# A change to a kernel

A Trainium2 kernel in raw Bass. Each change is traced through the code before it is run; then its result is given, and at the end why.

## The inputs

From the reference program:

~~~python
kernel_name = 'mk_sandwich_d1_jaxref_r4_185ccd'
_drawn_inputs = setup_inputs
def setup_inputs(seed: int=0):
    np.random.seed(seed)
    _w = jnp.asarray
    def _L0_attn_setup():
        import jax, jax.numpy as jnp
        import numpy as np
        EMBED = 1024
        HEADS = 16
        HEAD_DIM = EMBED // HEADS
        ROT = 64
        B, S = (1, 512)
        MASK_VAL = -1000000000.0
        def _rotate_every_two(x):
            r = jnp.stack((x[..., 1::2], x[..., ::2]), axis=-1)
            return r.reshape(x.shape)
        def _fixed_pos_embedding(seq_len, rot_dim):
            inv_freq = 1.0 / 10000.0 ** (jnp.arange(0, rot_dim, 2, dtype=jnp.float32) / rot_dim)
            t = jnp.arange(seq_len, dtype=jnp.float32)
            sinusoid = jnp.einsum('i,j->ij', t, inv_freq)
            return (jnp.sin(sinusoid), jnp.cos(sinusoid))
        def _apply_rotary(x, sin, cos):
            sin = jnp.repeat(sin[None, :, None, :], 2, axis=3)
            cos = jnp.repeat(cos[None, :, None, :], 2, axis=3)
            return x * cos + _rotate_every_two(x) * sin
        key = jax.random.key(seed)
        ks = jax.random.split(key, 5)
        sc = 0.02
        return {'hidden_states': jax.random.normal(ks[0], (B, S, EMBED), jnp.float32), 'Wq': jax.random.normal(ks[1], (EMBED, EMBED), jnp.float32) * sc, 'Wk': jax.random.normal(ks[2], (EMBED, EMBED), jnp.float32) * sc, 'Wv': jax.random.normal(ks[3], (EMBED, EMBED), jnp.float32) * sc, 'Wo': jax.random.normal(ks[4], (EMBED, EMBED), jnp.float32) * sc}
    _L0_attn_in = _L0_attn_setup()
    def _L0_ffn_setup():
        import jax, jax.numpy as jnp
        import numpy as np
        ALPHA = 32
        R = 16
        SCALING = ALPHA / R
        key = jax.random.key(seed)
        k1, k2, k3, k4 = jax.random.split(key, 4)
        B_, S, D = (4, 512, 1024)
        H, r, O = (8, R, 1024)
        x = jax.random.normal(k1, (B_, S, D), dtype=jnp.float32)
        A = jax.random.normal(k2, (H, r, D), dtype=jnp.float32) * 0.02
        Bm = jax.random.normal(k3, (H, O, r), dtype=jnp.float32) * 0.02
        Wr = jax.random.normal(k4, (H, D), dtype=jnp.float32) * 0.02
        br = jnp.zeros((H,), dtype=jnp.float32)
        return {'x': x, 'A': A, 'B': Bm, 'Wr': Wr, 'br': br}
    _L0_ffn_in = _L0_ffn_setup()
    _d = {'L0_attn_hidden_states': _L0_attn_in['hidden_states'], 'L0_attn_Wq': _L0_attn_in['Wq'], 'L0_attn_Wk': _L0_attn_in['Wk'], 'L0_attn_Wv': _L0_attn_in['Wv'], 'L0_attn_Wo': _L0_attn_in['Wo'], 'L0_ffn_A': _L0_ffn_in['A'], 'L0_ffn_B': _L0_ffn_in['B'], 'L0_ffn_Wr': _L0_ffn_in['Wr'], 'L0_ffn_br': _L0_ffn_in['br']}
    _x0 = _d['L0_attn_hidden_states']
    _d['L0_attn_hidden_states'] = jax.random.normal(jax.random.fold_in(jax.random.key(seed), 1), (4, 512, 1024), dtype=_x0.dtype)
    del _x0
    return _d
def setup_inputs(seed=0):
    import zlib
    import numpy as np
    out = dict(_drawn_inputs(seed))
    spreads = {'L0_ffn_br': (0.0, 0.1)}
    factors = {}
    for name, (base, spread) in spreads.items():
        noise = np.random.default_rng([zlib.crc32(name.encode()), seed]).standard_normal(out[name].shape)
        drawn = base * np.exp(spread * noise) if base else spread * noise
        out[name] = jnp.asarray(drawn.astype(out[name].dtype))
    for name, factor in factors.items():
        out[name] = (out[name] * factor).astype(out[name].dtype)
    return out
~~~

## The kernel

This version passes the check below. Parts that the changes do not touch are left out, as marked.

~~~python
from contextlib import ExitStack
import concourse.bass as bass
from concourse import mybir
F32 = mybir.dt.float32
F32R = mybir.dt.float32r
ALU = mybir.AluOpType
ACT = mybir.ActivationFunctionType
AX = mybir.AxisListType
P = 128
EMBED = 1024
SEQ = 512
BATCHES = 4
HEADS = 16
DH = EMBED // HEADS
TOKENS = BATCHES * SEQ
KC = EMBED // P
PAIRS = HEADS // 2
QT = SEQ // P
STEPS = 2 * QT
HALVES = 2
UNITS = PAIRS * BATCHES
UPH = UNITS // HALVES
GROUP_MM = 3 * KC
MM_STEP = 3 * GROUP_MM // STEPS
TILES = TOKENS // P
EXPERTS = 8
RANK = 16
HR = EXPERTS * RANK
LOGITS = EXPERTS
WLT = 384
LN_STEPS = 5
ARW = HR + LOGITS
SCORE_SCALE = float(EXPERTS) * (32.0 / RANK)
EPS = 1e-5
MASKED = -1e30
SOFT = 0.5 * DH ** -0.5
CHUNKS = 8
Y_FIRST = (((0, 0), (0, 1), (0, 2)), ((0, 3), (0, 4)), ((1, 0), (1, 1)), ((1, 2), (1, 3)), ((1, 4), (0, 5)),
           ((1, 5),), ((0, 6), (1, 6)), ((0, 7), (1, 7)))
Y_SECOND = ((0, 1), (2, 3, 4), (5, 6, 7))
WO_EARLY = UPH - 2
WO_SLOT = STEPS * (UNITS - 2)
WO_AT = {STEPS * WO_EARLY + 4: 0} | {WO_SLOT + s: c for s, c in ((4, 1), (9, 2), (10, 3), (12, 4), (13, 5), (16, 6), (17, 7))}
WO_POOL_AT = {STEPS * WO_EARLY + 6: 0} | {WO_SLOT + s: c for s, c in ((6, 1), (9, 2), (10, 3), (13, 4), (16, 5), (17, 6), (18, 7))}
EARLY = TILES // 2
AHEAD = EARLY // 2
PART = KC // 2
HOLD_AT = (4, 7)
X_BANKS = (4, 5, 6, 7, 2, 3)
def sandwich_kernel(nc, x, wqkv, wo, ar, bt, br, cos, sin, scratch, out):
    with ExitStack() as ctx:
        def sb(stack, name, shape, dt=F32):
            return stack.enter_context(nc.sbuf_tensor(name, shape, dt))
        def sem(name):
            return ctx.enter_context(nc.semaphore(name))
        bank = [ctx.enter_context(nc.psum_tensor(f"bank{i}", [P, 512], F32)) for i in range(8)]
        grp_ps = bank[0:2]
        sc_ps = bank[2:4]
        pt_ps = bank[4:6]
        o_ps = bank[6]
        tr_ps = bank[7]
        y_ps = [grp_ps, sc_ps]
        sL = ExitStack()
        sb(sL, "below", [P, 8192])
# ... lines 65 to 75 left out
        xT_hold = [nc.dram_tensor(f"xT_hold_{n}", (P, KC, 2 * SEQ), F32, kind="Internal").ap() for n in ("hi", "lo")]
        sA = ExitStack()
        xin = sb(sA, "xin", [P, 2, EMBED])
        xn = sb(sA, "xn", [P, 2, EMBED])
        sA.close()
        wo_own_hi = sb(ctx, "wo_own_hi", [P, 2, EMBED], F32R)
        wo_own_lo = sb(ctx, "wo_own_lo", [P, 2, EMBED], F32R)
        wo_hi = [wo_own_hi[:, c, :] for c in range(2)] + [big_hi[:, EMBED * c:EMBED * c + EMBED] for c in range(KC - 2)]
        wo_raw = [xn[:, c, :] for c in range(2)] + [land[:, EMBED * c:EMBED * c + EMBED] for c in range(KC - 2)]
        wo_lo = [wo_own_lo[:, c, :] for c in range(2)] + [big_lo[:, EMBED * c:EMBED * c + EMBED] for c in range(KC - 2)]
        oT = w_raw[:, 0:2, :].rearrange("p i (c t) -> p i c t", c=KC)
        ident = sb(ctx, "ident", [P, P])
        stats = sb(ctx, "stats", [P, 2, 6])
        mv = sb(ctx, "mv", [P, 2])
        hv = sb(ctx, "hv", [P, 1])
        eps = sb(ctx, "eps", [P, 1])
        nm0 = sb(ctx, "nm0", [P, 1])
        lnv = sb(ctx, "lnv", [P, 1])
        r0 = sb(ctx, "r0", [P, 1])
        rr = sb(ctx, "rr", [P, 1])
        rstd = sb(ctx, "rstd", [P, 1])
        nmr = sb(ctx, "nmr", [P, 1])
        rs1 = sb(ctx, "rs1", [P, 1])
        nm1 = sb(ctx, "nm1", [P, 2])
        rs2 = sb(ctx, "rs2", [P, 1])
        nm2 = sb(ctx, "nm2", [P, 1])
        nm3 = sb(ctx, "nm3", [P, 1])
        rstd_last = sb(ctx, "rstd_last", [P, 1])
        nmr_last = sb(ctx, "nmr_last", [P, 1])
        sB = ExitStack()
        q_hl = sb(sB, "q_hl", [P, 2, 2, SEQ], F32R)
        k_all = sb(sB, "k_all", [P, 2, 2, 2, SEQ], F32R)
        k_hh, k_lo = k_all[:, 0, :, :, :], k_all[:, 1, :, :, :]
        w_sum = sb(sB, "w_sum", [P, EMBED])
        rope = sb(sB, "rope", [P, SEQ])
        rot = sb(sB, "rot", [P, SEQ])
        mask = sb(sB, "mask", [P, SEQ])
        v_hl = sb(sB, "v_hl", [P, 2, QT, 2, 2 * DH], F32R)
        raw = sb(sB, "raw", [P, SEQ])
        sign = sb(sB, "sign", [P, 1])
        prob = sb(sB, "prob", [P, 4, SEQ])
        pT_hi = sb(sB, "pT_hi", [P, 2, QT, SEQ], F32R)
        pT_lo = sb(sB, "pT_lo", [P, 2, QT, SEQ], F32R)
        nmax = sb(sB, "nmax", [P, 4])
        rsum = sb(sB, "rsum", [P, 4])
        rinv = sb(sB, "rinv", [P, 4])
        o_low = sb(sB, "o_low", [DH, SEQ])
        o_sum = sb(sB, "o_sum", [DH, 2, SEQ])
        low_masked = sb(sB, "low_masked", [P, P])
        hold_hi = xin[:, 1, :].rearrange("p (c t) -> p c t", c=KC)
        hold_lo = xn[:, 1, :].rearrange("p (c t) -> p c t", c=KC)
        sB.close()
        sC = ExitStack()
        xres = land[:, EMBED * (KC - 2):EMBED * KC].rearrange("p (i n) -> p i n", i=2)
        bt_raw = w_raw[:, 2, :]
        bt_hi = w_hi[:, 2, :]
        bt_lo = w_lo[:, 2, :]
        x1 = sb(sC, "x1", [P, 2, EMBED])
        x1_last = sb(sC, "x1_last", [P, EMBED])
        ar_raw = sb(sC, "ar_raw", [P, KC, ARW])
        br_sb = sb(sC, "br_sb", [P, ARW])
        ar_hl = sb(sC, "ar_hl", [P, KC, 2 * ARW], F32R)
        ar_hi = ar_hl[:, :, 0:ARW]
        ar_lo = ar_hl[:, :, ARW:2 * ARW]
        x2T_hi = sb(sC, "x2T_hi", [P, KC, P], F32R)
        x2T_lo = sb(sC, "x2T_lo", [P, KC, P], F32R)
        ones = sb(sC, "ones", [P, P])
        ar_four = sb(sC, "ar_four", [P, 4, ARW])
        ar_sum = sb(sC, "ar_sum", [P, ARW])
        col_sum = sb(sC, "col_sum", [P, ARW])
        base = sb(sC, "base", [P, ARW])
        low_lo = sb(sC, "low_lo", [P, ARW])
        low = sb(sC, "low", [P, ARW])
        lmax = sb(sC, "lmax", [P, 1])
        lexp = sb(sC, "lexp", [P, LOGITS])
        lsum = sb(sC, "lsum", [P, 1])
        linv = sb(sC, "linv", [P, 1])
        score = sb(sC, "score", [P, LOGITS])
        wlow = sb(sC, "wlow", [P, HR])
        wlT_hi = sb(sC, "wlT_hi", [P, P], F32R)
        wlT_lo = sb(sC, "wlT_lo", [P, P], F32R)
        res = sb(sC, "res", [P, 2, EMBED])
        x1_shifted = sb(sC, "x1_shifted", [P, EMBED])
        sC.close()
        tables_in = sem("tables_in")
        x_in = [sem(f"x_in{i}") for i in range(4)]
        w_in = [sem(f"w_in{m}") for m in range(3)]
        consts = sem("consts")
        eps_set = sem("eps_set")
        k_zeroed = sem("k_zeroed")
        ln_stat = sem("ln_stat")
        ln_dve = sem("ln_dve")
        ln_act = sem("ln_act")
        normed = sem("normed")
        warm_set = sem("warm_set")
# ... lines 171 to 187 left out
        neg_done = sem("neg_done")
        low_added = sem("low_added")
        exp_done = sem("exp_done")
        inv_done = sem("inv_done")
# ... lines 192 to 247 left out
        def late(count, first):
            return not isinstance(count, int) or count >= first
        def real(u):
            return not isinstance(u, int) or 0 <= u < UNITS
        def trailing(u, s, lag):
            at = s - lag
            a, q = u - 1 + at // STEPS, at % STEPS
            return a, q, STEPS * a + q
        def x_fill(batch, c):
            return CHUNKS * batch + c
        def x_count(u, half, ahead):
            if ahead:
                return 2 * CHUNKS + 2 * (u - 2)
            return 2 * CHUNKS if half == 0 and isinstance(u, int) and u < 2 else 4 * CHUNKS
        def v_fill(u, half, ahead):
            return u - 1 + x_count(u, half, ahead)
        def x_chunks(u, s):
            return ([], [0, 1], [], [2, 3], [4, 5], [6, 7], [], [])[s] if isinstance(u, int) and u == 0 else []
        def prepares(u, ahead):
            return u == 1 if isinstance(u, int) and u < 2 else ahead and not (isinstance(u, int) and u == 2 * AHEAD + 1)
        def ahead_tile(u):
            return u + EARLY - 2
        def x_buffer(n):
            if not isinstance(n, int) or n >= EARLY:
                return xin[:, 0, :], x_in[0], 16 * (n - EARLY // 2 - 1)
            if n % 4 in (2, 3):
                return prob[:, 2 * (n % 4) - 4:2 * (n % 4) - 2, :].rearrange("p a b -> p (a b)"), x_in[n % 4], 16 * (n // 4) + 16
            return xin[:, n % 4, :], x_in[n % 4], 16 * (n // 4) + 16
        def x_bank(batch, c):
            return bank[X_BANKS[x_fill(batch, c) % len(X_BANKS)]]
# ... lines 278 to 294 left out
        def final(t):
            return isinstance(t, int) and t == TILES - 1
        def half(k):
            return slice(512 * k, 512 * k + 512)
        def x2_bank(t, k):
            if isinstance(t, int) and t == 0 and k == 1:
                return pt_ps[0]
            return grp_ps[0] if final(t) and k == 1 else tr_ps
        def x1_of(t, i):
            return x1_last if final(t) else x1[:, i, :]
        def mixed_by(t):
            return TILES + t + 1
        def e_bank(t, k):
            return sc_ps[k] if final(t) else pt_ps[k]
        def tiled(t):
            return not isinstance(t, int) or 0 <= t < TILES
        def ln_first(t):
            return TILES + 3 * t - 1 if late(t, 2) else TILES + 2 * t
        def ln_second(t):
            return ln_first(t) + 1
        def ln_third(t):
            return 4 * TILES - 1 if isinstance(t, int) and t == TILES - 1 else TILES + 3 * t + 4
        @block.sync
        def _(sp):
            def load_x(n):
                if not isinstance(n, int) or n >= EARLY:
                    sp.wait_ge(normed, n)
                elif n >= 4:
                    sp.wait_ge(normed, n - 3)
                dst, loaded, _ = x_buffer(n)
                sp.dma_start(dst, x[bass.ds(n * P, P), :]).then_inc(loaded, 16)
            def hold_x(n, kept_before):
                sp.wait_ge(tr_lo, kept_before + 2)
                for kept, staged in zip(xT_hold, (hold_hi, hold_lo)):
                    sp.dma_start(kept[:, :, bass.ds((n - EARLY) * P, P)], staged).then_inc(held, 16)
            def load_xT(b):
                sp.wait_ge(held, 32 * EARLY + 32)
                sp.wait_ge(grp_done, 3 * (UPH - 2 + b) + 3)
                for i in range(2):
                    for kept, xT in zip(xT_hold, (xT_hi, xT_lo)):
                        sp.dma_start(xT[:, b, PART * i:PART * i + PART, :].bitcast(F32), kept[:, PART * i:PART * i + PART, SEQ * b:SEQ * b + SEQ]
                                     ).then_inc(xT_in[2 * b + i], 16)
            def load_w(m, n, pair):
                if late(n, 1) and m < 2:
                    sp.wait_ge(w_sum_done[m], n)
                elif late(n, 1):
                    sp.wait_ge(w_hi_done[m], n)
                    sp.wait_ge(w_lo_done[m], n)
                sp.dma_start(w_raw[:, m, :], wqkv[m, pair, :, :]).then_inc(w_in[m], 16)
            def store_o(u, pair, b, half, h):
                if real(u):
                    sp.wait_ge(osum_done, 2 * u + h + 1)
                    batch = 2 * half + b
                    sp.dma_start(scratch[2 * pair + h, :, batch * SEQ:(batch + 1) * SEQ],
                                 o_sum[:, h, :]).then_inc(o_out[h], 16)
            def load_wo(c):
                if c == 0:
                    sp.wait_ge(held, 32 * EARLY + 32)
                    sp.wait_ge(normed, TILES)
                elif c == 2:
                    sp.wait_ge(grp_done, 3 * (UNITS - 1))
                elif c == 6:
                    sp.wait_ge(grp_done, 3 * UNITS)
                sp.dma_start(wo_raw[c], wo[c * P:(c + 1) * P, :]).then_inc(wo_in[c], 16)
            def load_oT(t, i):
                if late(t, 2):
                    sp.wait_ge(oT_lo_done, t - 1)
                sp.dma_start(oT[:, i, :, :],
                             scratch.rearrange("(c h) d t -> (h d) c t", h=2)[:, :, bass.ds(t * P, P)]
                             ).then_inc(oT_in[i], 16)
            def load_xres(t, i):
                if late(t, 2):
                    sp.wait_ge(x1_done, t - 1)
                sp.dma_start(xres[:, i, :], x[bass.ds(t * P, P), :]).then_inc(xres_in[i], 16)
# ... lines 369 to 458 left out
        def _(pool):
            pool.memset(eps[:, :], EPS).then_inc(eps_set, 1)
            pool.memset(ident[:, :], 0.0).then_inc(consts, 1)
            pool.memset(mask[:, :], 0.0).then_inc(consts, 1)
            pool.wait_ge(consts, 2)
            pool.affine_select(out=ident[:, :], in_=ident[:, :], compare_op=ALU.not_equal, fill=1.0,
                               base=0, pattern=[[-1, P]], channel_multiplier=1).then_inc(consts, 1)
            diag = mask[:, SEQ - P:SEQ]
            pool.affine_select(out=diag, in_=diag, compare_op=ALU.is_ge, fill=MASKED,
                               base=0, pattern=[[-1, P]], channel_multiplier=1).then_inc(consts, 1)
            def divide(u, s):
                a, q, g = trailing(u, s, 1)
                if real(a):
                    pool.wait_ge(inv_done, g + 1)
                    pool.sem_inc(gate_pool, 1)
                    p = prob[:, q % 4, 0:P * (q % QT + 1)]
                    pool.tensor_scalar(p, p, rinv[:, q % 4:q % 4 + 1], 1.0, ALU.mult, ALU.mult
                                       ).then_inc(prob_done, 1)
            def w_pairs(m, n):
                pool.wait_ge(w_in[m], 16 * n + 16)
                if m == 1:
                    pool.wait_ge(w_lo_done[0], n + 1)
                elif late(n, 1):
                    pool.wait_ge(w_lo_done[1], n)
                even, odd = w_raw[:, m, 0:EMBED:2], w_raw[:, m, 1:EMBED:2]
                pool.tensor_tensor(w_sum[:, 0:EMBED:2], even, odd, ALU.add)
                pool.tensor_tensor(w_sum[:, 1:EMBED:2], even, odd, ALU.subtract).then_inc(w_sum_done[m], 1)
            def w_low(m, n):
                pool.wait_ge(w_hi_done[m], n + 1)
                src = w_sum[:, :] if m < 2 else w_raw[:, m, :]
                pool.tensor_tensor(w_lo[:, m, :], src, w_hi[:, m, :].bitcast(F32), ALU.subtract
                                   ).then_inc(w_lo_done[m], 1)
# ... lines 491 to 517 left out
            def chunk_sums():
                pool.wait_ge(ffn_in, 32)
                pool.tensor_tensor(ar_four[:, :, :], ar_raw[:, 0:4, :], ar_raw[:, 4:8, :], ALU.add).then_inc(chunk_sum, 1)
                pool.wait_ge(chunk_sum, 1)
                pool.tensor_tensor(ar_four[:, 0:2, :], ar_four[:, 0:2, :], ar_four[:, 2:4, :], ALU.add).then_inc(chunk_sum, 1)
                pool.wait_ge(chunk_sum, 2)
                pool.tensor_tensor(ar_sum[:, :], ar_four[:, 0, :], ar_four[:, 1, :], ALU.add).then_inc(chunk_sum, 1)
            def wo_low(c):
                if c == 4:
                    pool.wait_ge(qk_lo_done, 4 * (UNITS - 1) + 2)
                pool.wait_ge(wo_hi_done, c + 1)
                pool.tensor_tensor(wo_lo[c], wo_raw[c], wo_hi[c].bitcast(F32), ALU.subtract
                                   ).then_inc(wo_lo_done, 1)
            def oT_low(t, i, c0=0, c1=KC):
                pool.wait_ge(oT_hi_done, t + 1)
                low = pool.tensor_tensor(oT_lo[:, i, c0:c1, :], oT[:, i, c0:c1, :], oT_hi[:, i, c0:c1, :].bitcast(F32),
                                         ALU.subtract)
                if c1 == KC:
                    low.then_inc(oT_lo_done, 1)
            run_slots(pool, slot)
            def mixed(t, i):
                pool.wait_ge(normed, mixed_by(t))
                pool.tensor_tensor(res[:, i, :], res[:, i, :], x1[:, i, :], ALU.add).then_inc(res_done, 1)
            def turn(t, i):
                if not final(t):
                    oT_low(t + 1, 1 - i)
                mixed(t - 2, i)
# ... lines 545 to 552 left out
            pool.wait_ge(before_norm, 1)
            pool.tensor_tensor(res[:, 0, half(0)], res[:, 0, half(0)], x1[:, 0, half(0)], ALU.add).then_inc(before_add, 1)
            pool.wait_ge(normed, mixed_by(TILES - 2))
            pool.tensor_tensor(res[:, 0, half(1)], res[:, 0, half(1)], x1[:, 0, half(1)], ALU.add).then_inc(res_done, 1)
        @block.scalar
        def _(act):
            def ln_start(n):
                act.wait_ge(ln_stat, 3 * n + 3)
                act.activation(lnv[:, :], mv[:, 1:2], ACT.Ln, bias=eps[:, 0:1]).then_inc(ln_act, 1)
                act.wait_ge(ln_act, 2 * n + 1)
                act.activation(r0[:, :], lnv[:, :], ACT.Exp, scale=-0.5).then_inc(ln_act, 1)
            def normal(dst, src, of_tile=(nmr, rstd)):
                return act.activation(dst, src, ACT.Identity, bias=of_tile[0][:, 0:1], scale=of_tile[1][:, 0:1])
            def x_normal(n):
                act.wait_ge(ln_dve, LN_STEPS * (n + 1))
                if isinstance(n, int) and 2 <= n < EARLY:
                    act.wait_ge(tr_done, x_fill((n - 2) // 4, 2 * ((n - 2) % 4) + 1) + 1)
                normal(xn[:, n % 2 if isinstance(n, int) and n < EARLY else 0, :], x_buffer(n)[0]).then_inc(normed, 1)
            def x_chunk(batch, c):
                act.wait_ge(tr_done, x_fill(batch, c) + 1)
                dst = xT_hi[:, batch % 2, 4 * (c % 2):4 * (c % 2) + 4, P * (c // 2):P * (c // 2) + P]
                act.activation(dst, x_bank(batch, c)[:, :].rearrange("p (c t) -> p c t", c=4), ACT.Copy).then_inc(tr_hi, 1)
            def hold_chunk(u, c, fill):
                act.wait_ge(tr_done, fill + c + 2)
                if c == 0:
                    act.wait_ge(held, 32 * (u - 1))
                act.activation(hold_hi[:, PART * c:PART * c + PART, :].bitcast(F32R),
                               tr_ps[:, :].rearrange("p (c t) -> p c t", c=PART), ACT.Copy).then_inc(tr_hi, 1)
            def w_high(m, n):
                if m < 2:
                    act.wait_ge(w_sum_done[m], n + 1)
                else:
                    act.wait_ge(w_in[m], 16 * n + 16)
                if late(n, 1):
                    act.wait_ge(grp_done, 6 * n - 2 + m)
                act.activation(w_hi[:, m, :], w_sum[:, :] if m < 2 else w_raw[:, m, :], ACT.Copy).then_inc(w_hi_done[m], 1)
            def exponent(u, s):
                a, q, g = trailing(u, s, 1)
                if real(a):
                    n = P * (q % QT + 1)
                    act.wait_ge(neg_done, g + 1)
                    act.activation(prob[:, q % 4, 0:n], prob[:, q % 4, 0:n], ACT.Exp, scale=-1.0,
                                   bias=nmax[:, q % 4:q % 4 + 1], accum_out=rsum[:, q % 4:q % 4 + 1]
                                   ).then_inc(exp_done, 1)
            def pt_high(u, s):
                a, q, g = trailing(u, s, 3)
                if real(a):
                    i, h = q % QT, q // QT
                    act.wait_ge(t_done, g + 1)
                    if late(a, 1):
                        act.wait_ge(pv_done, 2 * a + h - 1)
                    act.activation(pT_hi[:, h, 0:i + 1, P * i:P * i + P],
                                   pt_ps[q % 2][:, 0:P * (i + 1)].rearrange("p (j t) -> p j t", j=i + 1),
                                   ACT.Copy).then_inc(pt_hi_done, 1)
            def q_high(u, b):
                act.wait_ge(rot_done, 2 * u + 1)
                if late(u, 2):
                    act.wait_ge(s_done, STEPS * (u - 1))
                for h in range(2):
                    own = slice(DH * h, DH * h + DH)
                    act.activation(q_hl[own, b, h, :], rot[own, :], ACT.Copy).then_inc(qk_hi_done, 1)
            def k_high(u, b, h):
                own, other = slice(DH * h, DH * h + DH), slice(DH * (1 - h), DH * (1 - h) + DH)
                act.wait_ge(rot_done, 2 * u + 2)
                act.activation(k_hh[other, b, h, :], rot[own, :], ACT.Copy)
                act.activation(k_hh[own, b, h, :], rot[own, :], ACT.Copy).then_inc(qk_hi_done, 1)
            def v_raw(u, b):
                act.wait_ge(grp_done, 3 * u + 3)
                act.activation(raw[:, :], grp_ps[b][:, :], ACT.Copy).then_inc(v_read, 1)
            def v_high(u, b, fill):
                act.wait_ge(tr_done, fill + 1)
                if late(u, 2):
                    act.wait_ge(pv_done, 2 * (u - 1))
                act.activation(v_hl[:, b, :, :, 0:DH].rearrange("p j h d -> p (j h) d"),
                               tr_ps[:, :].rearrange("p (j d) -> p j d", d=DH), ACT.Copy).then_inc(v_hi_done, 1)
            def o_lower(a, h):
                n = 2 * a + h
                act.wait_ge(pv_done, n + 1)
                if late(n, 1):
                    act.wait_ge(osum_done, n)
                act.activation(o_low[:, :], o_ps[DH:2 * DH, :], ACT.Copy).then_inc(olow_done, 1)
            def first_slot():
                x_chunk(1, 0)
                x_chunk(1, 1)
                ln_start(6)
                x_normal(6)
                ln_start(7)
                q_high(0, 0)
                x_normal(7)
                for c in range(2, CHUNKS):
                    x_chunk(1, c)
                k_high(0, 0, 0)
                k_high(0, 0, 1)
# ... lines 646 to 704 left out
            def wo_high(c):
                act.wait_ge(wo_in[c], 16)
                act.activation(wo_hi[c], wo_raw[c], ACT.Copy).then_inc(wo_hi_done, 1)
            def oT_high(t, i, count):
                act.wait_ge(oT_in[i], count)
                if late(t, 2):
                    act.wait_ge(y_done, t - 1)
                act.activation(oT_hi[:, i, :, :], oT[:, i, :, :], ACT.Copy).then_inc(oT_hi_done, 1)
            act.wait_ge(eps_set, 1)
            act.preload_act_table_set("natural_log_exp_and_others")
            act.wait_ge(x_in[0], 16)
            act.activation(q_hl[:, 0, 0, :], xin[:, 0, 0:SEQ], ACT.Copy).then_inc(warm_set, 1)
            ln_start(0)
            x_normal(0)
# ... lines 719 to 738 left out
            def x2T_high(t, k):
                act.wait_ge(x2t_done, 2 * t + k + 1)
                if late(t, 1) and k == 0:
                    act.wait_ge(low_done, t)
                act.activation(x2T_hi[:, 4 * k:4 * k + 4, :], x2_bank(t, k)[:, :].rearrange("p (c t) -> p c t", c=4),
                               ACT.Copy).then_inc(x2T_hi_done, 1)
            def shift(dst):
                return act.activation(dst, dst, ACT.Identity, bias=nmr_last[:, 0:1], scale=1.0)
# ... lines 747 to 762 left out
            def logits_exp(t):
                act.wait_ge(soft_dve, 5 * t + 3)
                act.activation(lexp[:, :], low[:, HR:ARW], ACT.Exp, bias=lmax[:, 0:1],
                               accum_out=lsum[:, 0:1]).then_inc(soft_exp, 1)
            def wlT_high(t):
                act.wait_ge(wlt_done, t + 1)
                if late(t, 1):
                    act.wait_ge(e_done, t)
                act.activation(wlT_hi[:, :], o_ps[:, WLT:WLT + P], ACT.Copy).then_inc(wlT_hi_done, 1)
# ... lines 772 to 816 left out
        def _(dve):
            def ln_stats(src):
                dve.bn_stats(stats[:, 0, :], src[0]).then_inc(ln_stat, 1)
                dve.bn_stats(stats[:, 1, :], src[1]).then_inc(ln_stat, 1)
            def ln_variance(n):
                dve.wait_ge(ln_stat, 3 * n + 2)
                dve.sem_inc(gate_dve, 1)
                dve.bn_aggr(mv[:, :], stats[:, :, :].rearrange("p a b -> p (a b)")).then_inc(ln_stat, 1)
                dve.wait_ge(ln_stat, 3 * n + 3)
                dve.tensor_scalar(hv[:, :], mv[:, 1:2], EPS, -0.5, ALU.add, ALU.mult).then_inc(ln_dve, 1)
            def ln_scale(n, over=rstd, shift=nmr, read_by=None):
                dve.wait_ge(ln_act, 2 * n + 2)
                dve.wait_ge(ln_dve, LN_STEPS * n + 1)
                dve.tensor_scalar(rr[:, :], r0[:, :], hv[:, 0:1], r0[:, 0:1], ALU.mult, ALU.mult).then_inc(ln_dve, 1)
                dve.tensor_scalar(nm0[:, :], mv[:, 0:1], r0[:, 0:1], -1.0, ALU.mult, ALU.mult).then_inc(ln_dve, 1)
                if read_by is not None:
                    dve.wait_ge(normed, read_by)
                dve.wait_ge(ln_dve, LN_STEPS * n + 2)
                dve.tensor_scalar(over[:, :], rr[:, :], 1.5, r0[:, 0:1], ALU.add, ALU.mult).then_inc(ln_dve, 1)
                dve.wait_ge(ln_dve, LN_STEPS * n + 3)
                dve.tensor_scalar(shift[:, 0:1], rr[:, :], 1.5, nm0[:, 0:1], ALU.add, ALU.mult).then_inc(ln_dve, 1)
            def x_scale(n):
                ln_scale(n, rstd, nmr, n if late(n, 1) else None)
            def x_stats(n):
                tile, loaded, count = x_buffer(n)
                dve.wait_ge(loaded, count)
                ln_stats([tile[:, 0:512], tile[:, 512:1024]])
            def x_half(n, k):
                tile, loaded, count = x_buffer(n)
                dve.wait_ge(loaded, count)
                dve.bn_stats(stats[:, k, :], tile[:, 512 * k:512 * k + 512]).then_inc(ln_stat, 1)
            def x_variance(n):
                x_stats(n)
                ln_variance(n)
            def x_chunk(batch, c):
                dve.wait_ge(tr_hi, x_fill(batch, c) + 1)
                at = (slice(None), batch % 2, slice(4 * (c % 2), 4 * (c % 2) + 4),
                      slice(P * (c // 2), P * (c // 2) + P))
                dve.tensor_tensor(xT_lo[at], x_bank(batch, c)[:, :].rearrange("p (c t) -> p c t", c=4),
                                  xT_hi[at].bitcast(F32), ALU.subtract).then_inc(tr_lo, 1)
            def hold_chunk(u, c, half, ahead):
                dve.wait_ge(tr_hi, x_count(u, half, ahead) + c + 1)
                if c == 0:
                    dve.wait_ge(held, 32 * (u - 1))
                at = (slice(None), slice(PART * c, PART * c + PART), slice(None))
                dve.tensor_tensor(hold_lo[at].bitcast(F32R), tr_ps[:, :].rearrange("p (c t) -> p c t", c=PART),
                                  hold_hi[at], ALU.subtract).then_inc(tr_lo, 1)
            def negate(u, s):
                a, q, g = trailing(u, s, 1)
                if real(a):
                    n = P * (q % QT + 1)
                    dve.wait_ge(s_done, g + 1)
                    if late(g, 4):
                        dve.wait_ge(t_done, g - 3)
                    dve.sem_inc(gate_dve, 1)
                    added = mask[:, SEQ - n:SEQ]
                    if q % QT == 0:
                        added = low_masked[:, :]
                        dve.tensor_tensor(added, sc_ps[0][:, P:2 * P], mask[:, SEQ - P:SEQ], ALU.add).then_inc(low_added, 1)
                        dve.wait_ge(low_added, 2 * a + q // QT + 1)
                        dve.sem_inc(gate_dve, 1)
                    dve.tensor_tensor_reduce(prob[:, q % 4, 0:n], sc_ps[q % 2][:, 0:n], added,
                                             -SOFT, 3e38, ALU.add, ALU.min, nmax[:, q % 4:q % 4 + 1]
                                             ).then_inc(neg_done, 1)
            def invert(u, s):
                a, q, g = trailing(u, s, 1)
                if real(a):
                    dve.wait_ge(exp_done, g + 1)
                    if late(g, 4):
                        dve.wait_ge(prob_done, g - 3)
                    dve.reciprocal(rinv[:, q % 4:q % 4 + 1], rsum[:, q % 4:q % 4 + 1]).then_inc(inv_done, 1)
            def pt_low(u, s):
                a, q, g = trailing(u, s, 3)
                if real(a):
                    i, h = q % QT, q // QT
                    dve.wait_ge(pt_hi_done, g + 1)
                    at = (slice(None), h, slice(0, i + 1), slice(P * i, P * i + P))
                    dve.tensor_tensor(pT_lo[at], pt_ps[q % 2][:, 0:P * (i + 1)].rearrange("p (j t) -> p j t", j=i + 1),
                                      pT_hi[at].bitcast(F32), ALU.subtract).then_inc(pt_lo_done, 1)
            def rotate(u, b, k):
                m = 2 * u + k
                dve.wait_ge(grp_done, 3 * u + k + 1)
                if late(m, 1):
                    dve.wait_ge(qk_hi_done, 4 * u + 2 * k)
                    dve.wait_ge(qk_lo_done, 4 * u + 2 * k)
                dve.tensor_tensor(rot[:, :], grp_ps[(b + k) % 2][:, :], rope[:, :], ALU.mult).then_inc(rot_done, 1)
            def q_low(u, b, h):
                own, other = slice(DH * h, DH * h + DH), slice(DH * (1 - h), DH * (1 - h) + DH)
                dve.wait_ge(qk_hi_done, 4 * u + 1 + h)
                dve.tensor_tensor(q_hl[other, b, h, :], rot[own, :], q_hl[own, b, h, :].bitcast(F32),
                                  ALU.subtract).then_inc(qk_lo_done, 1)
            def k_low(u, b, h):
                own = slice(DH * h, DH * h + DH)
                dve.wait_ge(qk_hi_done, 4 * u + 3 + h)
                dve.tensor_tensor(k_lo[own, b, h, :], rot[own, :], k_hh[own, b, h, :].bitcast(F32), ALU.subtract
                                  ).then_inc(qk_lo_done, 1)
            def v_low(u, b):
                dve.wait_ge(v_hi_done, u + 1)
                dve.tensor_tensor(v_hl[:, b, :, :, DH:2 * DH].rearrange("p j h d -> p (j h) d"),
                                  tr_ps[:, :].rearrange("p (j d) -> p j d", d=DH),
                                  v_hl[:, b, :, :, 0:DH].rearrange("p j h d -> p (j h) d").bitcast(F32),
                                  ALU.subtract).then_inc(v_lo_done, 1)
            def o_add(a, h):
                dve.wait_ge(olow_done, 2 * a + h + 1)
                if late(a, 1):
                    dve.wait_ge(o_out[h], 16 * a)
                dve.tensor_tensor(o_sum[:, h, :], o_ps[0:DH, :], o_low[:, :], ALU.add).then_inc(osum_done, 1)
            def first_slot():
                x_half(6, 1)
# ... lines 926 to 990 left out
            def half_stats(k, src):
                dve.bn_stats(stats[:, k, :], src).then_inc(ln_stat, 1)
            def y_scale(t, i):
                ln_scale(ln_first(t), rs1, nm1[:, i:i + 1])
            def x1_half_sum(t, i, k):
                if k == 0:
                    dve.wait_ge(ln_dve, LN_STEPS * (ln_first(t) + 1))
                    dve.wait_ge(xres_in[i], 8 * (t - i) + 16)
                    if late(t, 2) and not final(t):
                        dve.wait_ge(res_done, t - 1)
                dve.scalar_tensor_tensor(out=x1_of(t, i)[:, half(k)], in0=y_ps[i][k][:, :], scalar=rs1[:, 0:1],
                                         in1=xres[:, i, half(k)], op0=ALU.mult, op1=ALU.add
                                         ).then_inc((x1_half, x1_done)[k], 1)
            def x1_stats(t, i, k):
                dve.wait_ge((x1_half, x1_done)[k], t + 1)
                half_stats(k, x1_of(t, i)[:, half(k)])
            def x1_scale(t):
                ln_scale(ln_second(t), rs2, nm2)
            def low_base(t):
                dve.wait_ge(ln_dve, LN_STEPS * (ln_second(t) + 1))
                dve.scalar_tensor_tensor(out=base[:, :], in0=col_sum[:, :], scalar=nm2[:, 0:1], in1=br_sb[:, :],
                                         op0=ALU.mult, op1=ALU.add).then_inc(base_done, 1)
            def y_variance(t, i):
                dve.wait_ge(y_done, t + 1)
                ln_stats([y[:, :] for y in y_ps[i]])
                ln_variance(ln_first(t))
            for h in range(2):
                dve.memset(k_lo[DH * (1 - h):DH * (1 - h) + DH, :, h, :].bitcast(F32), 0.0).then_inc(k_zeroed, 1)
            dve.wait_ge(consts, 4)
            dve.tensor_reduce(sign[:, :], ident[:, 1:P:2], AX.X, ALU.add).then_inc(rope_set, 1)
            dve.wait_ge(rope_set, 1)
            dve.tensor_scalar(sign[:, :], sign[:, :], -2.0, 1.0, ALU.mult, ALU.add).then_inc(rope_set, 1)
            def next_variance(n):
                dve.wait_ge(ln_dve, LN_STEPS * n)
                ln_variance(n)
# ... lines 1026 to 1053 left out
            dve.scalar_tensor_tensor(out=rope[:, :], in0=raw[:, :], scalar=sign[:, 0:1], in1=rope[:, :],
                                     op0=ALU.mult, op1=ALU.add).then_inc(rope_set, 1)
            run_slots(dve, slot)
            def e_stats(t, k):
                dve.wait_ge((e0_done, e_done)[k], t + 1)
                half_stats(k, e_bank(t, k)[:, :])
            def e_scale(t, i):
                if final(t):
                    ln_scale(ln_third(t), rstd_last, nmr_last)
                    return
                ln_scale(ln_third(t), rstd, nm3, mixed_by(t - 1))
                dve.wait_ge(ln_dve, LN_STEPS * (ln_third(t) + 1))
                dve.tensor_tensor(nmr[:, :], nm3[:, :], nm1[:, i:i + 1], ALU.add).then_inc(shifted, 1)
            def low_sum(t):
                m = 5 * t
                dve.wait_ge(low_done, t + 1)
                dve.wait_ge(base_done, t + 1)
                dve.scalar_tensor_tensor(out=low_lo[:, :], in0=o_ps[:, ARW:2 * ARW], scalar=rs2[:, 0:1], in1=base[:, :],
                                         op0=ALU.mult, op1=ALU.add).then_inc(soft_dve, 1)
                dve.wait_ge(soft_dve, m + 1)
                dve.scalar_tensor_tensor(out=low[:, :], in0=o_ps[:, 0:ARW], scalar=rs2[:, 0:1], in1=low_lo[:, :],
                                         op0=ALU.mult, op1=ALU.add).then_inc(soft_dve, 1)
                dve.wait_ge(soft_dve, m + 2)
                dve.tensor_reduce(lmax[:, :], low[:, HR:ARW], AX.X, ALU.max, negate=True).then_inc(soft_dve, 1)
# ... lines 1078 to 1091 left out
            def wlT_low(t):
                dve.wait_ge(wlT_hi_done, t + 1)
                dve.tensor_tensor(wlT_lo[:, :], o_ps[:, WLT:WLT + P], wlT_hi[:, :].bitcast(F32), ALU.subtract
                                  ).then_inc(wlT_lo_done, 1)
            def x2T_low(t, k):
                dve.wait_ge(x2T_hi_done, 2 * t + k + 1)
                dve.tensor_tensor(x2T_lo[:, 4 * k:4 * k + 4, :], x2_bank(t, k)[:, :].rearrange("p (c t) -> p c t", c=4),
                                  x2T_hi[:, 4 * k:4 * k + 4, :].bitcast(F32), ALU.subtract).then_inc(x2T_lo_done, 1)
# ... lines 1100 to 1178 left out
            dve.scalar_tensor_tensor(out=res[:, 1, half(1)], in0=e_bank(last, 1)[:, :], scalar=rstd_last[:, 0:1],
                                     in1=x1_shifted[:, half(1)], op0=ALU.mult, op1=ALU.add).then_inc(last_sum, 1)
            dve.wait_ge(last_res, 1)
            dve.tensor_tensor(res[:, 1, half(0)], res[:, 1, half(0)], x1_shifted[:, half(0)], ALU.add).then_inc(last_add, 1)
        @block.tensor
        def _(pe):
            def products(dst, terms, first, last):
                for n, (lhsT, rhs) in enumerate(terms):
                    mm = pe.matmul(dst, lhsT, rhs, start=first and n == 0, stop=last and n == len(terms) - 1)
                return mm
            def x_chunk(batch, c):
                f = x_fill(batch, c)
                pe.wait_ge(normed, 4 * batch + c // 2 + 1)
                reads = f + 1 - len(X_BANKS)
                if reads > 0:
                    pe.wait_ge(tr_hi, reads)
                    pe.wait_ge(tr_lo, reads)
                for k in range(4):
                    col = P * (4 * (c % 2) + k)
                    last = pe.transpose(x_bank(batch, c)[:, P * k:P * k + P], xn[:, c // 2 % 2, col:col + P], ident[:, :])
                last.then_inc(tr_done, 1)
            def warm(count):
                for _ in range(count):
                    pe.matmul(grp_ps[1][:, :], q_hl[:, 0, 0, 0:P], q_hl[:, 0, 0, :], start=True, stop=True)
            def hold_chunk(u, c, half, ahead):
                pe.wait_ge(normed, ahead_tile(u) + 1)
                if c == 0:
                    pe.wait_ge(v_hi_done, u)
                    pe.wait_ge(v_lo_done, u)
                else:
                    pe.wait_ge(tr_hi, x_count(u, half, ahead) + 1)
                    pe.wait_ge(tr_lo, x_count(u, half, ahead) + 1)
                for k in range(PART):
                    col = P * (PART * c + k)
                    last = pe.transpose(tr_ps[:, P * k:P * k + P], xn[:, 0, col:col + P], ident[:, :])
                last.then_inc(tr_done, 1)
            def v_turn(u, turned):
                pe.wait_ge(v_read, u + 1)
                pe.wait_ge(tr_hi, turned)
                pe.wait_ge(tr_lo, turned)
                if late(u, 1):
                    pe.wait_ge(v_hi_done, u)
                    pe.wait_ge(v_lo_done, u)
                for k in range(QT):
                    last = pe.transpose(tr_ps[:, P * k:P * k + P], raw[:, P * k:P * k + P], ident[:, :])
                last.then_inc(tr_done, 1)
            def project(u, b, n, half, first, count, early=False):
                for mm in range(first, first + count):
                    k, at = mm // GROUP_MM, mm % GROUP_MM
                    c, part = at // 3, at % 3
                    if at == 0:
                        pe.wait_ge(w_hi_done[k], n + 1)
                        pe.wait_ge(w_lo_done[k], n + 1)
                        if k == 1 and late(u, 1):
                            pe.wait_ge(v_read, u)
                        elif k == 2 or late(u, 1):
                            pe.wait_ge(rot_done, 2 * u + k // 2)
                        if isinstance(u, int) and u == 0 and k == 0 and early:
                            pe.wait_ge(tr_hi, PART)
                            pe.wait_ge(tr_lo, PART)
                        elif isinstance(u, int) and u in (0, 1) and k == 0:
                            pe.wait_ge(tr_hi, x_fill(b, CHUNKS - 1) + 1)
                            pe.wait_ge(tr_lo, x_fill(b, CHUNKS - 1) + 1)
                    if isinstance(u, int) and u in (UPH, UPH + 1) and k == 0 and part == 0 and c % PART == 0:
                        pe.wait_ge(xT_in[2 * b + c // PART], 32)
                    w = (w_lo if part == 2 else w_hi)[:, k, P * c:P * c + P]
                    xt = (xT_lo if part == 1 else xT_hi)[:, b, c, :]
                    halved = isinstance(u, int) and u == 0 and k == 0
                    cols = slice(0 if not halved or early else SEQ // 2, SEQ // 2 if early else SEQ)
                    done = pe.matmul(grp_ps[(b + k) % 2][:, cols], w, xt[:, cols], start=at == 0, stop=at == GROUP_MM - 1)
                    if at == GROUP_MM - 1 and not early:
                        done.then_inc(grp_done, 1)
            def scores(u, s, b):
                a, q, g = trailing(u, s, 1)
                if real(a):
                    ab = (b + 1 + (s - 1) // STEPS) % 2
                    i, h = q % QT, q // QT
                    if q % QT == 0:
                        pe.wait_ge(qk_lo_done, 4 * a + 3 + h)
                        pe.wait_ge(qk_hi_done, 4 * a + 3 + h)
                    if late(g, 2):
                        pe.wait_ge(neg_done, g - 1)
                    qc, kc = slice(P * i, P * i + P), slice(0, P * i + P)
                    if i == 0:
                        pe.matmul(sc_ps[0][:, 0:2 * P].rearrange("p (a n) -> p a n", a=2), q_hl[:, ab, h, qc],
                                  k_all[:, :, ab, h, kc], start=True, stop=True).then_inc(s_done, 1)
                    else:
                        products(sc_ps[q % 2][:, kc], [(q_hl[:, ab, h, qc], k_hh[:, ab, h, kc]),
                                                       (q_hl[:, ab, h, qc], k_lo[:, ab, h, kc])], True, True
                                 ).then_inc(s_done, 1)
            def turn_probs(u, s):
                a, q, g = trailing(u, s, 3)
                if real(a):
                    pe.wait_ge(prob_done, g + 1)
                    if late(g, 2):
                        pe.wait_ge(pt_hi_done, g - 1)
                        pe.wait_ge(pt_lo_done, g - 1)
                    for j in range(q % QT + 1):
                        last = pe.transpose(pt_ps[q % 2][:, P * j:P * j + P], prob[:, q % 4, P * j:P * j + P],
                                            ident[:, :])
                    last.then_inc(t_done, 1)
            def attend(a, b, h):
                if real(a):
                    g = STEPS * a + QT * h + QT - 1
                    pe.wait_ge(pt_hi_done, g + 1)
                    pe.wait_ge(pt_lo_done, g + 1)
                    if h == 0:
                        pe.wait_ge(v_hi_done, a + 1)
                        pe.wait_ge(v_lo_done, a + 1)
                    if late(2 * a + h, 1):
                        pe.wait_ge(osum_done, 2 * a + h)
                    for j in (0, 1, 3, 2):
                        cols = slice(P * j, SEQ)
                        if j != 2:
                            pe.matmul(o_ps[:, cols], v_hl[:, b, j, h, :], pT_hi[:, h, j, cols], start=j == 0, stop=False)
                        pe.matmul(o_ps[0:DH, cols], v_hl[:, b, j, h, 0:DH], pT_lo[:, h, j, cols], start=False, stop=False)
                        if j == 2:
                            last = pe.matmul(o_ps[:, cols], v_hl[:, b, j, h, :], pT_hi[:, h, j, cols], start=False, stop=True)
                    last.then_inc(pv_done, 1)
            def y_half(t, i, k, c0, c1):
                if k == 0 and c0 == 0 and c1 > c0:
                    if isinstance(t, int) and t == 0:
                        pe.wait_ge(rot_done, 2 * UNITS)
                    pe.wait_ge(oT_hi_done, t + 1)
                    pe.wait_ge(oT_lo_done, t + 1)
                    if isinstance(t, int) and t == 1:
                        pe.wait_ge(neg_done, STEPS * UNITS - 1)
                    if late(t, 2):
                        pe.wait_ge(x1_done, t - 1)
                if isinstance(t, int) and t == 0 and k == 1 and c0 == 0:
                    pe.wait_ge(v_read, UNITS)
# ... lines 1310 to 1328 left out
                    def project_third(k):
                        if real(u):
                            project(u, b, n, half, MM_STEP * s + third * k, third)
# ... lines 1332 to 1378 left out
            def columns():
                pe.wait_ge(ones_set, 1)
                pe.wait_ge(chunk_sum, 3)
                pe.wait_ge(pt_hi_done, STEPS * UNITS)
                pe.wait_ge(pt_lo_done, STEPS * UNITS)
                pe.matmul(pt_ps[1][:, 0:ARW], ones[:, :], ar_sum[:, :], start=True, stop=True).then_inc(col_done, 1)
# ... lines 1385 to 1415 left out
            def experts(t):
                experts_half(t, 0)
                experts_half(t, 1)
            def low_turn(t):
                pe.wait_ge(wlow_done, t + 1)
                pe.transpose(o_ps[:, WLT:WLT + P], wlow[:, :], ident[:, :]).then_inc(wlt_done, 1)
            def keep_warm(count):
                for _ in range(count):
                    pe.matmul(grp_ps[1][:, :], wo_hi[0][:, 0:P], wo_hi[0][:, 0:512], start=True, stop=True)
# ... lines 1425 to 1474 left out
def kernel(L0_attn_hidden_states, L0_attn_Wq, L0_attn_Wk, L0_attn_Wv, L0_attn_Wo, L0_ffn_A, L0_ffn_B, L0_ffn_Wr,
# ... lines 1476 to 1479 left out
    def pair_blocks(w):
        w = np.asarray(w).reshape(KC, P, PAIRS, P)
        return w.transpose(2, 1, 0, 3).reshape(PAIRS, P, KC * P)
# ... lines 1483 to 1486 left out
    br = np.tile(np.asarray(L0_ffn_br)[None, :], (P, 1))
    inv = (np.float32(1.0) / np.float32(10000.0) ** (np.arange(0, DH, 2, dtype=np.float32) / np.float32(DH)))
    angle = np.tile(np.repeat(inv.astype(np.float32), 2), 2)[:, None] * np.arange(SEQ, dtype=np.float32)[None, :]
# ... lines 1490 to 1500 left out
    args = {n: nc.dram_tensor(f"in_{n}", a.shape, F32, kind="ExternalInput").ap() for n, a in arrays.items()}
    scratch = nc.dram_tensor("attention_out", (HEADS, DH, TOKENS), F32, kind="Internal").ap()
    out = nc.dram_tensor("out", (TOKENS, EMBED), F32, kind="ExternalOutput").ap()
    sandwich_kernel(nc, args["x"], args["wqkv"], args["wo"], args["ar"], args["bt"], args["br"], args["cos"],
                    args["sin"], scratch, out)
    r = run_bass_kernel_spmd(nc, [{f"in_{n}": a for n, a in arrays.items()}], core_ids=[0])
    return r.results[0]["out"].reshape(BATCHES, SEQ, EMBED)
~~~

## The check

Each version is built for the chip and then run in the instruction-level simulator with its race detector on. The run must end, and the outputs must be finite and agree with the reference within bounds. A version can fail by a data race, a semaphore race, a deadlock, NaN or inf, wrong values, a read of memory that it has not written, or a refusal by the build. The simulator fills memory that was never written with NaN and refuses most reads of bytes that still belong to an earlier tile.

## Change 1, to the kernel above

~~~diff
--- before.py
+++ after.py
@@ -121,7 +121,6 @@
         rinv = sb(sB, "rinv", [P, 4])
         o_low = sb(sB, "o_low", [DH, SEQ])
         o_sum = sb(sB, "o_sum", [DH, 2, SEQ])
-        low_masked = sb(sB, "low_masked", [P, P])
         hold_hi = xin[:, 1, :].rearrange("p (c t) -> p c t", c=KC)
         hold_lo = xn[:, 1, :].rearrange("p (c t) -> p c t", c=KC)
         sB.close()
@@ -870,10 +869,10 @@
                         dve.wait_ge(t_done, g - 3)
                     dve.sem_inc(gate_dve, 1)
                     added = mask[:, SEQ - n:SEQ]
-                    if q % QT == 0:
-                        added = low_masked[:, :]
-                        dve.tensor_tensor(added, sc_ps[0][:, P:2 * P], mask[:, SEQ - P:SEQ], ALU.add).then_inc(low_added, 1)
-                        dve.wait_ge(low_added, 2 * a + q // QT + 1)
+                    if q % QT < 2:
+                        added = prob[:, q % 4, 2 * P:2 * P + n]
+                        dve.tensor_tensor(added, sc_ps[q % 2][:, n:2 * n], mask[:, SEQ - n:SEQ], ALU.add).then_inc(low_added, 1)
+                        dve.wait_ge(low_added, 4 * a + 2 * (q // QT) + q % QT + 1)
                         dve.sem_inc(gate_dve, 1)
                     dve.tensor_tensor_reduce(prob[:, q % 4, 0:n], sc_ps[q % 2][:, 0:n], added,
                                              -SOFT, 3e38, ALU.add, ALU.min, nmax[:, q % 4:q % 4 + 1]
@@ -1259,8 +1258,8 @@
                     if late(g, 2):
                         pe.wait_ge(neg_done, g - 1)
                     qc, kc = slice(P * i, P * i + P), slice(0, P * i + P)
-                    if i == 0:
-                        pe.matmul(sc_ps[0][:, 0:2 * P].rearrange("p (a n) -> p a n", a=2), q_hl[:, ab, h, qc],
+                    if i < 2:
+                        pe.matmul(sc_ps[q % 2][:, 0:2 * P * (i + 1)].rearrange("p (a n) -> p a n", a=2), q_hl[:, ab, h, qc],
                                   k_all[:, :, ab, h, kc], start=True, stop=True).then_inc(s_done, 1)
                     else:
                         products(sc_ps[q % 2][:, kc], [(q_hl[:, ab, h, qc], k_hh[:, ab, h, kc]),
~~~

### Trace

1. Diff, in order.
 - SBUF: `low_masked` ([P, P], 512 B per partition) leaves sB.
 - DVE `negate`: the branch `q % QT == 0` becomes `q % QT < 2`. Its scratch becomes `prob[:, q % 4, 2P:2P+n]`, its PSUM source `sc_ps[q % 2][:, n:2n]`, its mask `mask[:, SEQ-n:SEQ]`, and the wait on `low_added` becomes `4a + 2(q//QT) + q%QT + 1`. `gate_dve` gains increments.
 - PE `scores`: `i < 2` now uses one matmul into `sc_ps[q % 2][:, 0:2P(i+1)]`, with both halves of `k_all` as moving operand.

2. Removed tile. `low_masked` is the last allocation of sB before `sB.close()`, so no other sB tile moves. `hold_hi` and `hold_lo` are views of `xin` and `xn`. The printed use of the name in `negate` was the one line `added = low_masked[:, :]`, which is replaced. Space only shrinks.

3. Shapes of the new matmul. For i=0, kc is 0:128 and the output is 256 columns, as before, in bank 2 (q=0 and q=4 are both even). For i=1, q is 1 or 5, so the output is `sc_ps[1]`, bank 3, columns 0:512, viewed as [P, 2, 256]. The moving operand `k_all[:, :, ab, h, 0:256]` is [P, 2, 256], 512 elements with partitions in dim 0. The output is 512 × 4 = 2048 B. The Trainium skill's PSUM page allows one matmul up to one bank of 512 fp32, which is exactly met.

4. Does splitting give the right sum? `k_hh` is `k_all[:, 0]` and `k_lo` is `k_all[:, 1]`. Block 0 holds q·k_hh in columns 0:n and block 1 holds q·k_lo in n:2n. The old pair accumulated these two. The scratch is block 1 + mask, and `tensor_tensor_reduce` adds block 0 to it. For i=1, n=256: block 1 is 256:512, and `mask[:, 256:512]` has zeros for 128 columns and then the causal diagonal, the same mask slice the old i=1 path used. The sum is the same up to rounding.

5. Are the k_lo bytes all written? `k_low` writes the own half; the other half is set to zero by the `dve.memset(k_lo[...])` calls. The wait `qk_lo_done >= 4a+3+h` stands at q=0 and q=4 on the same PE queue, before i=1. The old second product read the same k_lo columns 0:256, so the source data needed is unchanged.

6. Bank 3 reuse. At g=1 no `neg_done` wait applies. Before it, bank 3 held x_chunk fill 11 (11 % 6 = 5, X_BANKS[5] = 3). The x_chunk consumers on ACT and DVE read all 512 columns. `project` for u=0 and u=1 waits `tr_hi` and `tr_lo` at `x_fill(b, 7) + 1`, which is 16 for the batch-1 unit. Does that stand before scores of a=0? Those scores begin in unit 1. `k_high(0,…)` follows ACT's x_chunks, and `k_low` shares DVE with the low chunks, whose instructions precede it in `first_slot`; part of that order on DVE is left out. The old write of 0:256 already overlapped each of those full-bank reads, so the same accesses need the same ordering; the wider write adds no new conflicting instruction there.
 At g=9 (a=1, q=1) the previous user of the bank is g=7, with 512 columns. PE waits `neg_done >= 8`, which is the completion of g=7's reduce. At g=5 it waits 4, covering g=3. At g=253 it waits 252, covering g=251. Closed.

7. Does DVE finish with the bank before it is overwritten? Step g's `neg_done` comes from the reduce, which starts after `low_added` shows the first add complete. Both PSUM reads are therefore behind `neg_done`, and PE's g+2 waits for g+1. PE writing g+1 meanwhile uses the other bank.

8. `low_added` values. Each unit makes four increments, at q = 0, 1, 4, 5. Waits for a=0: 0+0+0+1=1, 0+0+1+1=2, 0+2+0+1=3, 0+2+1+1=4. For a=1: 5, 6, 7, 8. For a=31: 125 to 128. Every wait meets exactly its own increment, all from DVE in order, including a register-valued a since q stays a Python integer. A leftover wait elsewhere would be affected; none is printed.

9. `gate_dve`. The new branch adds one increment for each of 64 steps. Printed code only increments this semaphore and never waits on it, so no printed threshold shifts.

10. Operand legality. The first add takes one PSUM and one SBUF input, the reduce likewise. The VectorE limit of one PSUM tensor input holds. All start at partition 0, and all are fp32.

11. Does the scratch overlap live probabilities? q % 4 equals q % QT, so slot 0 holds n=128 and slot 1 holds n=256. Scratch is 256:384 in slot 0 and 256:512 in slot 1. Output and later exp, divide and transpose touch only 0:128 and 0:256. Steps with n=384 or 512 use slots 2 and 3. In-instruction overlap is absent too: output ends at 256, input starts at 256.

12. WAR on the scratch. Slot 1 is rewritten four steps later, at g=5 after g=1. Its only reader was g=1's reduce on DVE. The new add waits `t_done >= g-3` = 2, and t_done 2 follows prob_done 2, inv_done, exp_done 2 and neg_done 2. Reader complete. For g=4 the wait is t_done ≥ 1, covering g=0.

13. Early use of `prob` as an x buffer. Tiles 2 and 6 occupy `prob[:, 0:2, :]` in full. Is the normalisation of tile 6 over before g=0's scratch write? ACT increments `normed` after reading; PE's `x_chunk(1, c)` waits normed ≥ 7 for c=4,5 and ≥ 8 for c=6,7; ACT's x_chunk waits `tr_done`, then `k_high(0, …)` gives `qk_hi_done`, then PE's scores give `s_done`, on which DVE waits. The DMA load of tile 6 precedes the normalisation. Closed.

14. Late overlap with sC. In bytes from the shared base, ignoring small padding, prob starts near 45060, so scratch is 46084–46596 and 48132–49156. sC's `res` spans about 41100–49292, so both lie in `res[:, 1]`. Could `res[:, 1]` be written early? It first holds tile 1's result, and tile 1's y waits `neg_done >= 255`, while the last scratch use is g=253, done at 254. The early-loaded `ar_raw` and `br_sb` lie below 17184, far away. The mixture lines are left out, but they depend on y of that tile. Closed.

15. Weighing: no fault is found in printed lines. The riskiest new access is the scratch in the upper half of `prob` slots 0 and 1. Before it, tile 6's reads are closed by the normed → tr_done → qk_hi_done → s_done chain, and its reuse by `dve.wait_ge(t_done, g - 3)`. The full-bank matmul is closed by `pe.wait_ge(neg_done, g - 1)`. The forecast is that the version should pass.

Verdict before the run: it passes the check (chance of passing: 92 in 100).

### Result

The version passed the check. It also gave the right result on a Trainium2 chip.

## Why change 1 passed

A near version was refused by the build:

~~~text
AssertionError: ran out of SBUF while allocating tensor low_masked (dt.float32[128, 256]); need 1024B, have 672B (base=228672, top=229344)
  line 1504, in kernel: sandwich_kernel(nc, args["x"], args["wqkv"], args["wo"], args["ar"], args["bt"], args["br"], args["cos"],
  line 124, in sandwich_kernel: low_masked = sb(sB, "low_masked", [P, 2 * P])
  line 53, in sb: return stack.enter_context(nc.sbuf_tensor(name, shape, dt))
~~~

From that version to this one:

~~~diff
--- before.py
+++ after.py
@@ -122,5 +122,4 @@
         o_low = sb(sB, "o_low", [DH, SEQ])
         o_sum = sb(sB, "o_sum", [DH, 2, SEQ])
-        low_masked = sb(sB, "low_masked", [P, 2 * P])
         hold_hi = xin[:, 1, :].rearrange("p (c t) -> p c t", c=KC)
         hold_lo = xn[:, 1, :].rearrange("p (c t) -> p c t", c=KC)
@@ -872,5 +871,5 @@
                     added = mask[:, SEQ - n:SEQ]
                     if q % QT < 2:
-                        added = low_masked[:, 0:n]
+                        added = prob[:, q % 4, 2 * P:2 * P + n]
                         dve.tensor_tensor(added, sc_ps[q % 2][:, n:2 * n], mask[:, SEQ - n:SEQ], ALU.add).then_inc(low_added, 1)
                         dve.wait_ge(low_added, 4 * a + 2 * (q // QT) + q % QT + 1)
~~~

SBUF is nearly full at this point. The message for the near version gives base=228672 and top=229344, so 672 B remain. `low_masked` as `[P, 2 * P]` needs 1024 B, while the earlier `[P, P]` tile took 512 B and fitted. The rule, from the message, is that a new tile must fit the bytes left. Widening the scratch to 256 columns for `q % QT < 2` breaks it. The tested version removes the allocation and sets `added = prob[:, q % 4, 2 * P:2 * P + n]`.

That places scratch inside a live buffer, and the code keeps it sound. Steps with q % 4 of 0 or 1 use only columns 0:128 or 0:256 of their slot, and the scratch starts at 256. The wider steps use slots 2 and 3. The `low_added` wait, 1 to 4 for a=0 and 125 to 128 for a=31, orders the add before the reduce, and `dve.wait_ge(t_done, g - 3)` guards reuse of the slot. The matmul for i=1 fills 512 fp32, exactly the one-bank limit of the Trainium skill's PSUM page, and `pe.wait_ge(neg_done, g - 1)` protects that bank.

The trace in hindsight. The forecast was right. Step 2 covers the risk of space, since an allocation leaves and none enters. Steps 11 to 13 decide the case by showing that the scratch never meets live columns of `prob`; steps 3 and 6 close the full-bank matmul. The byte figures of step 14 recount: `prob` at 45060, scratch at 46084 to 46596 and 48132 to 49156, `res` from 41100 to 49292. Step 6 partly rested on the left-out `first_slot`, and step 14 on left-out mixture lines. Steps 2, 8 and 9 relied on no use of `low_masked`, `low_added` or `gate_dve` in unprinted lines. The pass settles these doubts for the simulator, and the chip run gave the right result.

To carry over. When a change widens a scratch operand in a kernel whose SBUF is nearly full, compare the new tile's bytes with the bytes left. If the scratch moves into a live buffer instead, check per slot which columns every later reader and writer touches, and which wait guards the slot's reuse.
